# A change to a kernel

A Trainium2 kernel in raw Bass. Each change is traced through the code before it is run; then its result is given, and at the end why.

## The inputs

From the reference program:

~~~python
kernel_name = 'mk_gnn_resnorm_d4_gnn_r8_f2c5f4'
~~~

The reference program's inputs, by name, type and shape:

~~~text
x: float32 [12500, 64]
src: int32 [200000]
dst: int32 [200000]
edge_attr_64: float32 [200000, 64]
edge_type_8: int32 [200000]
edge_weight: float32 [200000]
L0_gnn_W_self: float32 [64, 64]
L0_gnn_W_neigh: float32 [64, 64]
L0_gnn_bias: float32 [64]
L1_gnn_W1: float32 [64, 64]
L1_gnn_b1: float32 [64]
L1_gnn_W2: float32 [64, 64]
L1_gnn_b2: float32 [64]
L2_gnn_W: float32 [64, 128]
L2_gnn_b: float32 [64]
L2_gnn_gamma: float32 [64]
L2_gnn_beta: float32 [64]
L3_gnn_W_self: float32 [64, 64]
L3_gnn_b_self: float32 [64]
L3_gnn_W: float32 [8, 64, 64]
L3_gnn_att_src: float32 [8, 64]
L3_gnn_att_dst: float32 [8, 64]
L3_gnn_bias: float32 [8, 64]
~~~

## The kernel

This version passes the check below. Parts that the changes do not touch are left out, as marked.

~~~python
import concourse.bass as bass
from concourse import mybir
from contextlib import ExitStack
N, E, D, R = 12500, 200000, 64, 8
P, S = 128, 8
GE = P * S
G = -(-E // GE)
EP = G * GE
Q = 4
IT = G // Q
W = 128
NW = -(-N // W)
NP = NW * W
FW = 32
# ... lines 15 to 20 left out
HROW = 72
T = EP // P
SG = G // 2
CH = 14
# ... lines 25 to 29 left out
LAG = 2 * CH + 4
BODY = 2 * CH
# ... lines 32 to 42 left out
def program(nc, x, src_p, dst_p, type_p, weight_p, dst_f, type_f, dst_c, dst_w, type_w, edge_attr, weights, out):
    f32, i32, i16, bf16 = mybir.dt.float32, mybir.dt.int32, mybir.dt.int16, mybir.dt.bfloat16
# ... lines 45 to 52 left out
    with ExitStack() as ctx:
        sb = lambda n, s, d=f32: ctx.enter_context(nc.sbuf_tensor(n, s, d))
        ps = lambda n, s: ctx.enter_context(nc.psum_tensor(n, s, f32))
        sem = lambda n: ctx.enter_context(nc.semaphore(n))
        ident, iota = sb("ident", [128, 128]), sb("iota", [128, W])
        fine_col, node_col = sb("fine_col", [128, NP // FW]), sb("node_col", [128, NW])
        half_col = sb("half_col", [128, 2 * NW])
        rel_col = sb("rel_col", [128, R])
        wt = {n: sb("w_" + n, [128 if n == "wcat" else s[0], s[1]]) for n, s in WEIGHTS}
        wn66, wj66 = sb("wn66", [D + 2, D + 2]), sb("wj66", [D + 2, D])
        wd65, wself2 = sb("wd65", [65, D]), sb("wself2", [2 * D, D])
        sdw, brow = sb("sdw", [2 * D, 2 * R]), sb("brow", [1, HROW])
        ident_b = sb("ident_b", [HROW + 1, HROW])
        eps_col, root_table = sb("eps_col", [128, 1]), sb("root_table", [128, NS_ROOTS])
        idx = sb("idx", [P, Q, S], i32)
        gat = sb("gat", [P, Q, S, HROW])
        ea = sb("ea", [P, Q, S, D])
        msg = sb("msg", [P, 2, S, HROW])
        oh = sb("oh", [P, 2, S, W])
# ... lines 72 to 78 stand in the diff
        deg = sb("deg", [128, NW])
        dtab = sb("dtab", [128, NW, 2 * R])
        win = sb("win", [1, 3, G + 1], i32)
# ... lines 82 to 89 stand in the diff
            size = 1
            for n in shape:
                size *= n
# ... lines 93 to 98 stand in the diff
        sd, self_w = sb("sd", [128, BT, 2 * R]), sb("self_w", [128, BT, R])
        bn, bnm = sb("bn", [D, 25, 6]), sb("bnm", [D, 6])
        trip_flat, scan_flat = trip[0:P, :], trip_s[0:P, :]
        dtab3 = trip_s[:, :].bitcast(bf16).rearrange("p (w v c k r) -> p w v c k r", w=NW, v=2, c=2, k=3)
        dtab_v = [dtab, part_of(sum_t, 9000, NW, 2 * R)]
        src_i, type_i, dst_i = [trip_flat.bitcast(i32)[:, k * T:(k + 1) * T] for k in range(3)]
        dstn_i = scan_flat.bitcast(i32)[:, 0:T + H]
        dst16 = scan_flat[:, 2 * T:2 * T + T // 2].bitcast(i16)
        stat_i = oh[0:SG, :, :, :].rearrange("p a s w -> p (a s w)")[:, 0:2 * GE].bitcast(i32)
# ... lines 108 to 115 left out
        hre = ea[:, :, :, :].rearrange("p q s d -> p (q s d)")[:, 0:2 * S * HROW]
        hre = hre.rearrange("p (u s c) -> p u s c", u=2, s=S)
# ... lines 118 to 125 left out
        any_score, any_self_row, any_type_i = any_cut[0], any_cut[1], any_cut[3].bitcast(i32)
        any_type, any_off, any_alpha = any_cut[4], any_cut[6], any_cut[7]
        any_mask, any_val = [sum_t[:, k * HE:(k + R) * HE].rearrange("p (r e) -> p r e", r=R) for k in (8, 16)]
        any_dst = drow[:, 0, 0:HE]
        any_max, any_self = dtab[:, :, 0:R], dtab[:, :, R:2 * R]
        any_den = part_of(trip_s, 0, NW, R)
        any_col = trip_s[:, NW * R:(NW + 1) * R].unsqueeze(1)
        any_row = ea[0:1, 0, :, :].rearrange("a s d -> a (s d)")[:, 0:HE]
        p_all = ps("p_all", [128, 4, 512])
        p_sum, p_tr = p_all[:, 0:2, :], p_all[:, 2:4, :]
        p_a, p_b = ps("p_a", [128, 2, 512]), ps("p_b", [128, 2, 512])
# ... lines 137 to 142 stand in the diff
        sd_bank = [p_sum[:, k, 0:(BT + 1 - k) // 2 * 2 * R].rearrange("p (t c) -> p t c", c=2 * R) for k in range(2)]
        y_bank = [p_a[:, 1, 0:4 * HROW].rearrange("p (t c) -> p t c", c=HROW),
                  p_b[:, 0, 0:3 * HROW].rearrange("p (t c) -> p t c", c=HROW)]
        s_load = [sem(f"s_load{k}") for k in range(4)]
# ... lines 147 to 149 left out
        s_key, s_keyst, s_zero = sem("s_key"), sem("s_keyst"), sem("s_zero")
# ... lines 151 to 156 left out
        s_pre, s_msg = sem("s_pre"), sem("s_msg")
# ... lines 158 to 163 left out
        s_near, s_scores, s_laid, s_evict = sem("s_near"), sem("s_scores"), sem("s_laid"), sem("s_evict")
        s_leaky = sem("s_leaky")
        s_gap, s_exp, s_parts, s_back = sem("s_gap"), sem("s_exp"), sem("s_parts"), sem("s_back")
        s_alpha, s_alphad, s_falls = sem("s_alpha"), sem("s_alphad"), sem("s_falls")
# ... lines 168 to 171 left out
        NS = 6
# ... lines 173 to 176 left out
        s_stage = {n: sem(f"s_stage{n}") for n in (0, 1, 2, 4, 5)}
        s_mid = {n: sem(f"s_mid{n}") for n in (1, 2, 3, 5)}
        s_act = {n: sem(f"s_act{n}") for n in (1, 2, 3, 4)}
        s_mm = [sem(f"s_mm{n}") for n in range(NS)]
        s_sqrt_in, s_sqrt = sem("s_sqrt_in"), sem("s_sqrt")
        roots_upto = {0: 0, 1: 2 * NB, 3: 3 * NB, 5: 4 * NB}
        s_y = {n: sem(f"s_y{n}") for n in (0, 1, 3, 4, 5)}
        s_yst = [sem(f"s_yst{u}") for u in range(2)]
        s_yfree = {n: sem(f"s_yfree{n}") for n in (0, 1, 3, 4, 5)}
        s_table = sem("s_table")
# ... lines 187 to 199 stand in the diff
        block = ctx.enter_context(nc.Block())
        class Chain:
            def __init__(self, eng, s):
                self.eng, self.s, self.n = eng, s, 0
# ... lines 204 to 217 left out
        def wait_for(eng, s, v):
            if isinstance(v, int):
                eng.wait_ge(s, v)
            else:
                wait_reg(eng, s, v)
# ... lines 223 to 244 left out
        def live(c):
            return c < 2 * BODY
        def slot_turn(it, c):
            return it * (BODY // Q) + c // Q
        def chunk_of(it, i):
            return it * 2 + (i // CH - 1), i % CH
        def group_windows(eng, table, g):
            v = eng.value_load(win[0:1, table, bass.ds(g, 1)], min_val=0, max_val=(NW * G << 16) - 1)
            return eng.snap((v >> 7) & 511), eng.snap((v & 127) + 1), eng.snap(v >> 16)
        def within(v, most):
            return nc.s_assert_within(v, 0, most, skip_runtime_bounds_check_because=(
                "a group's last window holds its largest dst, which is below NP"))
# ... lines 257 to 259 left out
        def two_step(eng, first, second):
            def snap(v):
                return v if isinstance(v, int) else eng.snap(v)
# ... lines 263 to 281 left out
        def of_group(buf, g):
            return buf[:, bass.ds(g, 1), :].rearrange("p a s -> p (a s)")
        def bc(ap, *shape):
            return ap.to_broadcast(list(shape))
        def by_tile(ap, width):
            return bc(ap.unsqueeze(2), P, S, width)
# ... lines 288 to 294 left out
        def _(sp):
            flat = "p g s -> p (g s)"
            sp.dma_start(stat_i, dst_f.rearrange("(a g e) -> g a e", a=2, g=SG)).then_inc(s_load[0], 16)
            sp.dma_start(dst_i, dst_p.rearrange(flat)).then_inc(s_load[1], 16)
            sp.dma_start(edge_w[:, 0:G, :].rearrange(flat), weight_p.rearrange(flat)).then_inc(s_load[2], 16)
# ... lines 300 to 304 left out
            for name, _ in WEIGHTS:
                sp.dma_start(wt[name][0:weights[name].shape[0], :], weights[name]).then_inc(s_wload, 16)
            sp.dma_start(wt["wcat"][D:2 * D, :], weights["wcat"]).then_inc(s_wload, 16)
            for k in range(2):
                sp.dma_start(wself2[half(k), :], weights["wself"]).then_inc(s_wload, 16)
            sp.wait_ge(s_prep, 1)
            sp.dma_start(wn66[0:D, 0:D], weights["wn"]).then_inc(s_patch, 16)
            sp.dma_start(ident_b[HROW:HROW + 1, :], brow[0:1, :]).then_inc(s_patch, 16)
            sp.dma_start(wd65[D:D + 1, :], weights["b2"]).then_inc(s_patch, 16)
# ... lines 314 to 325 left out
            def dense_io(n):
# ... lines 327 to 345 left out
                def give(u, it, b, last=False):
                    if n == 2:
                        return
                    wait = wait_reg if not isinstance(b, int) else (lambda e, s, v: e.wait_ge(s, v))
                    wait(sp, s_y[n], b + 1)
                    if n == 4:
                        wait(sp, s_act[n], b + 1)
# ... lines 353 to 431 left out
            def feed(it, i, lo):
                t = it * BODY + i
                a, lo_a = t - LAG, lo - LAG
# ... lines 435 to 453 left out
            with sp.If(out_of_order(sp)):
# ... lines 455 to 481 left out
                sp.wait_ge(s_zero, 3)
# ... lines 483 to 497 left out
                for k in range(3):
                    with sp.Fori(0, G) as g:
                        for h in range(2):
# ... lines 501 to 512 left out
                            if k == 2:
                                sp.dma_start(alpha_d[bass.ds(e, HE)].unsqueeze(0), any_row).then_inc(s_any_dma, 16)
                                sp.wait_ge(s_any_dma, 80)
                sp.dma_start(edge_w[:, 0:G, :], alpha_d.rearrange("(g p s) -> p g s", g=G, p=P)).then_inc(s_alphad, 16)
                for u in range(2):
                    sp.dma_start(gat[:, u, :, :].rearrange("p s c -> p (s c)"), he_d[u, :, :]).then_inc(s_held[u], 16)
# ... lines 519 to 527 left out
        def _(pool):
# ... lines 529 to 533 left out
            nc.gpsimd.iota(iota[:, :], pattern=[[1, W]], base=0, channel_multiplier=0, **exact).then_inc(s_const, 1)
# ... lines 535 to 540 left out
            nc.gpsimd.iota(rel_col[:, :], pattern=[[1, R]], base=0, channel_multiplier=0, **exact).then_inc(s_const, 1)
# ... lines 542 to 576 left out
        def _(act):
# ... lines 578 to 585 left out
            def stage_in(n, width):
                def copies(it, u, b):
                    wait_reg(act, s_mm[n], b + 1)
# ... lines 589 to 592 left out
                    nc.scalar.activation(xt[0:D, u, :], p_tr_flat[0:D, 0:BC], ACT.Copy).then_inc(s_stage[n], 1)
                return copies
            def take_turned(n, u, b):
# ... lines 596 to 598 left out
                nc.scalar.activation(xt[0:D, u, pairs:pairs + W], turn_bank[n][u][0:D, pairs:pairs + W], ACT.Copy)\
                    .then_inc(s_stage[n], 1)
            def roots(n, per):
                at = list(roots_upto).index(n)
# ... lines 603 to 607 left out
            def shared(n):
                at = list(roots_upto).index(n)
                nc.scalar.activation(root_table[:, at:at + 1], eps_col[:, 0:1], ACT.Sqrt)
            def stage0(it, u, b):
                wait_for(act, s_block, b + 1)
                copies0(it, u, b)
            copies0 = stage_in(0, D + 2)
            def pass0(it, c):
# ... lines 616 to 622 stand in the diff
                if j == 10:
                    square_root(0, b, 1, 2)
            def hidden_rows(u, b):
                wait_for(act, s_mid[1], b + 1)
                for h, bank in ((0, p_a), (1, p_b)):
                    ins = nc.scalar.activation(xt[0:D, u, h * HB:(h + 1) * HB], bank[0:D, 0, 0:HB], ACT.Relu,
                                               bias=wt["b1"][:, 0:1])
                ins.then_inc(s_act[1], 1)
            def pass1(it, c):
                j, b, u = block_of(it, c)
                if live(c):
                    t = it * BODY + c
                    wait_for(act, s_pre, t + 1)
                    nc.scalar.activation(msg[:, c % 2, :, 0:D], ea[:, c % Q, :, :], ACT.Relu).then_inc(s_msg, 1)
                    wait_for(act, s_msg, t + (G + 1))
# ... lines 638 to 644 left out
            def turn2(u, b):
                wait_for(act, s_mm[2], b + 1)
                wait_for(act, s_tr[2], b + 3)
                nc.scalar.activation(stage[0:D + 1, u, :], p_tr_flat[0:D + 1, 0:BC], ACT.Copy)\
# ... lines 649 to 655 stand in the diff
            def layers34():
                act.wait_ge(s_bn, 1)
                nc.scalar.activation(bnm[:, 2:3], bnm[:, 1:2], ACT.Sqrt, bias=eps_col[0:D, 0:1]).then_inc(s_bnr, 1)
                act.wait_ge(s_bn, 2)
                def scale_shift(it, u, b):
                    wait_reg(act, s_mid[3], b + 1)
                    nc.scalar.activation(stage[0:D, u, :], sum_t[0:D, nodes(b)], ACT.Identity,
                                         bias=bnm[:, 4:5], scale=bnm[:, 3:4]).then_inc(s_act[3], 1)
                two_step(act, scale_shift, roots(3, 1))
                act.wait_ge(s_zero, 1)
                def turned(it, u, b):
                    wait_reg(act, s_mm[4], b + 1)
                    take_turned(4, u, b)
                def even_tiles(it, u, b):
# ... lines 670 to 676 left out
                    act.sem_inc(s_act[4], 1)
                two_step(act, turned, even_tiles)
                act.wait_ge(s_zero, 2)
# ... lines 680 to 682 left out
                act.wait_ge(s_zero, 3)
# ... lines 684 to 688 left out
            def landed(it, i):
                q, t = i % Q, it * BODY + i
                wait_for(act, s_gat[q], it * (128 * BODY // Q) + 128 * (i // Q + 1 + 3 * IT))
                act.dma_start(he_d[bass.ds(t, 1), :, :].rearrange("a p e -> (a p) e"),
                              gat[:, q, :, :].rearrange("p s c -> p (s c)")).then_inc(s_hest[q], 16)
                nc.scalar.activation(score[0:P, bass.ds(t + 1, 1), 0, :].rearrange("p a s -> p (a s)"),
                                     gat[:, q, :, D], ACT.Copy).then_inc(s_scan_copy, 1)
            def weigh(it, i, lo_a):
                a, u = it * BODY + (i - LAG), i % 2
                if lo_a % CH == 0:
                    wait_for(act, s_alpha, it * 2 + ((i - LAG) // CH + 1))
                wait_for(act, s_held[u], it * (8 * BODY) + 16 * ((i - LAG) // 2 + 1))
# ... lines 701 to 709 stand in the diff
                wait_for(act, s_laid, k * 2 + 1)
                nc.scalar.activation(to_chunk(edge_s, H, GE), of_turned(p_tr_flat[0:CR, :]), ACT.Copy)
                nc.scalar.activation(to_chunk(edge_s, 0, H), of_turned(p_a[0:CR, 0, 0:H]), ACT.Copy)
                nc.scalar.activation(to_chunk(edge_s, H + GE, H), of_turned(p_a[0:CR, 0, H:2 * H]), ACT.Copy)\
                    .then_inc(s_evict, 1)
            def exponents(k):
                wait_for(act, s_gap, k * 2 + 1)
                nc.scalar.activation(edge_s[:, 0:L], edge_s[:, 0:L], ACT.Exp, scale=-1.0).then_inc(s_exp, 1)
                wait_for(act, s_gap, k * 2 + 2)
                nc.scalar.activation(self_s[:, H:H + GE], self_s[:, H:H + GE], ACT.Exp, scale=-1.0).then_inc(s_exp, 1)
            def store_and_weigh(it, i, lo):
                if LAG <= lo:
# ... lines 722 to 732 left out
            with act.If(out_of_order(act)):
# ... lines 734 to 737 left out
                with act.Fori(0, IT) as it:
                    for q in range(Q):
                        wait_reg(act, s_pre, it * Q + (q + 1))
                        nc.scalar.activation(msg[:, q % 2, :, 0:D], ea[:, q, :, :], ACT.Relu).then_inc(s_msg, 1)
                        wait_reg(act, s_msg, it * Q + (G + q + 1))
                        act.sem_inc(s_free[q], 1)
                def hidden(it, u, b):
# ... lines 745 to 748 left out
                    ins.then_inc(s_act[1], 1)
                two_step(act, hidden, roots(1, 1))
                with act.Fori(0, NI) as it:
                    for u in range(2):
                        b = act.snap(it * 2 + u)
                        wait_reg(act, s_mm[2], b + 1)
                        wait_reg(act, s_tr[2], b + 3)
                        nc.scalar.activation(stage[0:D + 1, u, :], p_tr_flat[0:D + 1, 0:BC], ACT.Copy)\
                            .then_inc(s_stage[2], 1)
                layers34()
                with act.Fori(0, IT) as it:
                    for q in range(Q):
                        t = act.snap(it * Q + q)
                        wait_reg(act, s_gat[q], it * 128 + 128 * (1 + 3 * IT))
                        act.dma_start(he_d[bass.ds(t, 1), :, :].rearrange("a p e -> (a p) e"),
                                      gat[:, q, :, :].rearrange("p s c -> p (s c)")).then_inc(s_hest[q], 16)
                        nc.scalar.activation(score[0:P, bass.ds(t + 1, 1), 0, :].rearrange("p a s -> p (a s)"),
                                             gat[:, q, :, D], ACT.Copy).then_inc(s_scan_copy, 1)
# ... lines 767 to 770 left out
                nc.scalar.activation(any_den, any_self, ACT.Exp).then_inc(s_exp, 1)
# ... lines 772 to 781 left out
        def _(pe):
            pe.wait_ge(s_const, 2)
            pe.wait_ge(s_cols, 1)
            for c in range(6):
                for a in range(2):
                    at, bank = (c % 2) * G + a * SG, p_b[0:1, 0, :] if c > 3 else p_a[0:1, c // 2, :]
# ... lines 788 to 796 left out
            nc.tensor.matmul(p_b[0:1, 1, 0:P], falls[:, 0:1], ident[0:P, 0:P], start=True, stop=True).then_inc(s_rows, 1)
# ... lines 798 to 811 left out
            def transposes(n, width, src):
                for t in range(BT):
                    ins = nc.tensor.transpose(p_tr[0:width, t // 4, (t % 4) * W:(t % 4 + 1) * W], src(t), ident[:, :])
                ins.then_inc(s_tr[n], 1)
            def tile(buf, u, t, k):
                return buf[0:k, u, t * W:(t + 1) * W]
            def turn_rows(n):
                def take(it, u, b):
                    wait_reg(pe, s_xs[u], it * 16 + 16 * (1 + NI * n))
                    wait_reg(pe, s_stage[n], b + 1)
                    transposes(n, D, lambda t: xs[:, u, t, :])
                return take
            def turn_pairs(n):
                def take(it, u, b):
                    wait_reg(pe, s_xs[u], it * 16 + 16 * (1 + NI * n))
                    wait_reg(pe, s_stage[n], b + 1)
# ... lines 828 to 833 left out
            def all_relations(n, u, b):
# ... lines 835 to 840 left out
                pe.sem_inc(s_mm[n], 1)
            def products0(it, u, b):
                wait_reg(pe, s_stage[0], b + 2)
# ... lines 844 to 849 left out
                ins.then_inc(s_mm[0], 1)
            def layer1(it, u, b):
                wait_reg(pe, s_xs[u], it * 16 + 16 * (1 + NI * 1))
                wait_reg(pe, s_stage[1], b + 1)
                transposes(1, D, lambda t: xs[:, u, t, :])
                wait_reg(pe, s_stage[1], b + 2)
# ... lines 856 to 860 left out
            def layer2(it, u, b):
                wait_reg(pe, s_act[1], b + 1)
# ... lines 863 to 865 left out
                ins.then_inc(s_mm[1], 1)
            def add_up(n, it, c, width, lhs):
                t = it * BODY + c
                if n < 2:
                    wait_for(pe, s_msg, t + (1 + G * n))
                else:
                    wait_for(pe, s_gat[c % Q], it * (128 * BODY // Q) + 128 * (c // Q + 1 + 2 * IT))
                for s in range(S):
                    if s % (S // 2) == 0:
                        wait_for(pe, s_oh[n][s // (S // 2)], t + 1)
                    ins = nc.tensor.matmul(p_sum[0:width, c % 2, 0:W], lhs(s), oh[:, c % 2, s, :],
                                           start=(s == 0), stop=(s == S - 1))
                ins.then_inc(s_agg[n], 1)
            def turn_block(n, it, c, u, b):
                wait_for(pe, s_xs[u], it * 16 + 16 * ((c - CH - SETTLE) // CH // 2 + 1 + NI * n))
                wait_for(pe, s_stage[n], b + 1)
                transposes(n, D, lambda t: xs[:, u, t, :])
            def pass0(it, c):
# ... lines 884 to 888 left out
                if j == 3:
                    wait_for(pe, s_stage[0], b + 2)
# ... lines 891 to 896 left out
                    ins.then_inc(s_mm[0], 1)
            def pass1(it, c):
# ... lines 899 to 903 left out
                if j == 3:
                    wait_for(pe, s_stage[1], b + 2)
                    wait_for(pe, s_xfree[1], b + 2)
                    for h, bank in ((0, p_a), (1, p_b)):
# ... lines 908 to 910 left out
                if j == 5:
                    wait_for(pe, s_act[1], b + 1)
                    for t in range(BT):
                        ins = nc.tensor.matmul(p_a[:, 0, t * D:(t + 1) * D], tile(xt, u, t, D + 1),
                                               wt["w2b"][:, :], start=True, stop=True)
# ... lines 916 to 928 stand in the diff
                    for h, bank in ((0, p_a), (1, p_b)):
                        nc.tensor.matmul(bank[0:D, 0, 0:HB], wd65[:, :], stage[0:D + 1, u, h * HB:(h + 1) * HB],
                                         start=True, stop=False)
# ... lines 932 to 937 stand in the diff
                with pe.Fori(0, NI) as it:
                    for u in range(2):
                        b = pe.snap(it * 2 + u)
                        wait_reg(pe, s_mid[3], b + 3)
                        wait_reg(pe, s_xfree[3], b + 1)
                        for t in range(BT):
                            ins = nc.tensor.transpose(p_b[:, u, t * D:(t + 1) * D], tile(xt, u, t, D), ident[0:D, 0:D])
                        ins.then_inc(s_mm[3], 1)
            layer3()
            def products4(it, u, b):
                wait_reg(pe, s_stage[4], b + 2)
# ... lines 949 to 955 left out
            def look(t):
                first, cnt, cum = group_windows(pe, 2, t)
                with pe.Fori(0, cnt) as k:
                    wait_reg(pe, s_oh[3][0], cum + k + 1)
                    w = within(first + k * 2, 2 * NW - 1)
                    table = dtab3.rearrange("p w v c k r -> p (w v) (c k r)")[:, bass.ds(w, 1), :]
                    table = table.rearrange("p a e -> p (a e)")
                    for s in range(S):
                        ins = nc.tensor.matmul(p_sum[:, 0, s * 6 * R:(s + 1) * 6 * R], oht_tile[:, :, s], table,
                                               start=True, stop=True)
# ... lines 966 to 972 stand in the diff
                ins.then_inc(s_agg[4], 1)
            def turned(to, some_wide, at, some):
                row = some_wide[:, at:at + CH, :].rearrange("p g r -> p (g r)")
                return nc.tensor.matmul(to, row, some, start=True, stop=True)
            def lay_scores(k):
                wait_for(pe, s_scores, k + 1)
# ... lines 979 to 981 left out
                for side, at, some in ((0, 0, ident[:, P - width:P]), (1, 2, ident[:, 0:width])):
                    for s in range(S):
                        o = side * H + s * width
                        ins = turned(p_a[0:CR, 0, o:o + width], wide[s], at, some)
                ins.then_inc(s_laid, 1)
            def lay_self(k):
                wait_for(pe, s_leaky, k + 1)
                for s in range(S):
                    ins = turned(p_tr_flat[0:CR, s * P:(s + 1) * P], wide_self[:, s, :, :], 0, ident[:, :])
                ins.then_inc(s_laid, 1)
# ... lines 992 to 997 left out
            def back_exponents(k):
                wait_for(pe, s_exp, k * 2 + 1)
                back(edge_s, 0)
            def back_sums(k):
                wait_for(pe, s_parts, k + 1)
                back(near_dst, S * CH).then_inc(s_back, 1)
# ... lines 1004 to 1017 left out
            with pe.If(out_of_order(pe)):
                pe.sem_inc(s_redo, 1)
                pe.wait_ge(s_go, 1)
                sum_pass(0, D + 2, lambda it, q: wait_reg(pe, s_msg, it * Q + (q + 1)), lambda q, s: msg[:, q % 2, s, 0:D + 2])
# ... lines 1022 to 1026 left out
                sum_pass(1, D, lambda it, q: wait_reg(pe, s_msg, it * Q + (G + q + 1)), lambda q, s: msg[:, q % 2, s, 0:D])
# ... lines 1028 to 1035 left out
                with pe.Fori(0, NI) as it:
                    for u in range(2):
                        b = pe.snap(it * 2 + u)
                        wait_reg(pe, s_act[2], b + 1)
                        wait_reg(pe, s_stage[2], b + 1)
                        transposes(2, D + 1, lambda t: xd[:, u, t, :])
                        wait_reg(pe, s_stage[2], b + 2)
# ... lines 1043 to 1048 left out
                        ins.then_inc(s_mm[2], 1)
# ... lines 1050 to 1058 left out
                sum_pass(5, HROW, lambda it, q: wait_reg(pe, s_msg, it * Q + (2 * G + q + 1)),
                         lambda q, s: msg[:, q % 2, s, :])
            def products5(it, u, b):
                wait_reg(pe, s_stage[5], b + 2)
# ... lines 1063 to 1073 left out
        def _(dve):
# ... lines 1075 to 1090 left out
            vec.memset(msg[:, :, :, D + 1], 1.0).then_inc(s_vconst, 1)
# ... lines 1092 to 1096 left out
            for table, shift in ((0, 5), (1, 7), (2, 6)):
                lo, steps = ends_i[:, 2, :], ends_i[:, 3, :]
# ... lines 1099 to 1113 left out
            for table in range(3):
                first, more, before, upto_g = (wrows[:, 2 * table, :], wrows[:, 2 * table + 1, :],
# ... lines 1116 to 1182 left out
            def sum_windows(n, width, g, first, cnt, cum):
                with dve.Fori(0, cnt) as k:
                    at = dve.snap(within(first + k * (W // FW), (NP - 1) // FW))
                    for h in range(2):
                        half_one_hot(0, g, at, h).then_inc(s_oh[n][h], 1)
# ... lines 1188 to 1190 left out
            def sum_pass(n, width, prepare, done=None):
# ... lines 1192 to 1194 left out
                with dve.Fori(0, IT) as it:
                    for q in range(Q):
                        g = it * Q + q
                        first, cnt, cum = group_windows(dve, 0, g)
# ... lines 1199 to 1203 left out
            def weighted(it, q, g):
# ... lines 1205 to 1207 left out
                vec.tensor_tensor(msg[:, q % 2, :, 0:D], gat[:, q, :, 0:D], by_tile(w, D), ALU.mult)\
                    .then_inc(s_msg, 1)
                wait_reg(dve, s_msg, it * Q + (q + 1))
# ... lines 1211 to 1228 left out
            at_group = {}
# ... lines 1230 to 1244 left out
            def loaded(n, it, c, u):
                wait_for(dve, s_xs[u], it * 16 + 16 * ((c - CH - SETTLE) // CH // 2 + 1 + NI * n))
            def add_up(n, it, c, width):
                t = it * BODY + (c - 1)
                if c % BODY == 0:
                    at_group[(c - 1) % 2] = within(group_windows(dve, 0, t)[0], (NP - 1) // FW)
                at = at_group[(c - 1) % 2]
                wait_for(dve, s_agg[n], t + 1)
                part = sum_t[0:width, bass.ds(at * FW, W)]
                return vec.tensor_tensor(part, part, p_sum[0:width, (c - 1) % 2, 0:W], ALU.add)
            def one_hots(n, it, c):
                t = it * BODY + c
                at = at_group[c % 2] = within(group_windows(dve, 0, t)[0], (NP - 1) // FW)
                g = t if isinstance(t, int) else dve.snap(t)
                for h in range(2):
                    half_one_hot(c % 2, g, at, h).then_inc(s_oh[n][h], 1)
# ... lines 1261 to 1264 left out
            def pass0(it, c):
                j, b, u = block_of(it, c)
                ch.start()
                if live(c):
                    t, q = it * BODY + c, c % Q
                    wait_for(dve, s_gat[q], it * (128 * BODY // Q) + 128 * (c // Q + 1))
                    w = of_group(edge_w, t)
                    vec.tensor_copy(msg[:, c % 2, :, D], w)
                    vec.tensor_tensor(msg[:, c % 2, :, 0:D], gat[:, q, :, 0:D], by_tile(w, D), ALU.mult)\
                        .then_inc(s_msg, 1)
# ... lines 1275 to 1280 stand in the diff
                        ins.then_inc(s_block, 1)
                        wait_for(dve, s_block, b + 1)
                    else:
                        ch(ins)
                elif j == 1:
                    vec.memset(r1[0:1, 0:1], 0.0).then_inc(s_block, 1)
                if j == 4:
                    wait_for(dve, s_mm[0], b + 3)
                    nb = bank(p_b, 0, D + 2)
                    ch.add(vec.tensor_copy(deg[:, bass.ds(b * BT, BT)], nb[:, :, D + 1]))
# ... lines 1291 to 1310 left out
            def pass1(it, c):
                j, b, u = block_of(it, c)
                ch.start()
                if live(c):
# ... lines 1315 to 1317 left out
                    vec.tensor_tensor(ea[:, q, :, :], ea[:, q, :, :], gat[:, q, :, 0:D], ALU.add).then_inc(s_pre, 1)
# ... lines 1319 to 1321 left out
                if j == 2:
                    wait_for(dve, s_tr[1], b + 1)
                    vec.tensor_tensor(stage[0:D, u, :], p_tr_flat[0:D, 0:BC], sum_t[0:D, nodes(b)], ALU.add)\
                        .then_inc(s_stage[1], 1)
                if j == 6:
                    wait_for(dve, s_mm[1], b + 3)
                    loaded(1, it, c, u)
                    ch(vec.tensor_tensor(yn, bank(p_a, 0, D), xs[:, u, :, :], ALU.add))
# ... lines 1330 to 1334 left out
                    normal_rows(1, 1, b, u)
            def pass2(it, c):
                j, b, u = block_of(it, c)
# ... lines 1338 to 1365 stand in the diff
                start_pass(n, width)
                behind_the_pass(dve, take)
            def finish(n, p):
                def residual(it, u, b):
                    ch.start()
                    wait_reg(dve, s_mm[n], b + 3)
# ... lines 1372 to 1376 left out
            def layers34():
# ... lines 1378 to 1390 left out
                def leaky(it, u, b):
                    wait_reg(dve, s_act[3], b + 1)
# ... lines 1393 to 1399 left out
                dve.sem_inc(s_zero, 1)
# ... lines 1401 to 1425 left out
                dve.sem_inc(s_zero, 1)
# ... lines 1427 to 1434 left out
                ch(vec.memset(trip_flat, 0.0))
                dve.sem_inc(s_zero, 1)
            layers34()
# ... lines 1438 to 1447 stand in the diff
                    ch2 = Chain(dve, s_vch)
                    ch2.start()
                    w = dve.snap(within(first + k * 2, 2 * NW - 1))
                    vec.tensor_scalar(oht[:, :], drow[:, u, :], half_col[:, bass.ds(w, 1)], None,
                                      ALU.is_equal).then_inc(s_oh[3][0], 1)
                    meanwhile()
                    wait_reg(dve, s_agg[3], cum + k + 1)
# ... lines 1455 to 1471 stand in the diff
            def add_sums(a, at):
                wait_for(dve, s_agg[4], a + 1)
                part = sum_t[0:HROW, bass.ds(at * FW, W)]
                ch(vec.tensor_tensor(part, part, p_b[0:HROW, 0, 0:W], ALU.add))
            mid = slice(H, H + GE)
            def widen(k):
                by_rel = lambda at, n, c, s, to: bc(score[0:P, bass.ds(k * CH + at, n), c, s:to].rearrange("p g s -> p s g")
                                                    .unsqueeze(3), P, to - s, n, R)
                ch.add(vec.tensor_copy(wide_most, by_rel(0, CH + 2, 0, 0, S - 1)))
                ch.add(vec.tensor_copy(wide_last, by_rel(0, CH + 2, 0, S - 1, S)))
                ch(vec.tensor_copy(wide_self, by_rel(1, CH, 1, 0, S)))
                dve.sem_inc(s_scores, 1)
# ... lines 1484 to 1488 left out
            def others(k):
                wait_for(dve, s_near, k * 32 + 32)
                ch(vec.tensor_scalar(best[:, 0:L], near_type_i[:, 0:L], own_rel[:, 0:1], -BREAK, ALU.not_equal, ALU.mult))
            def own_scores(k):
                wait_for(dve, s_evict, k + 1)
# ... lines 1494 to 1498 left out
                dve.sem_inc(s_leaky, 1)
                ch(vec.tensor_tensor(edge_s[:, 0:L], edge_s[:, 0:L], best[:, 0:L], ALU.add))
            def own_self(k):
                wait_for(dve, s_laid, k * 2 + 2)
# ... lines 1503 to 1514 left out
            def gaps(k):
                vec.scalar_tensor_tensor(out=edge_s[:, 0:L], in0=best[:, 0:L], scalar=-BREAK / 16, in1=edge_s[:, 0:L],
                                         op0=ALU.max, op1=ALU.subtract).then_inc(s_gap, 1)
                vec.scalar_tensor_tensor(out=self_s[:, mid], in0=best[:, mid], scalar=-BREAK / 16, in1=self_s[:, mid],
                                         op0=ALU.max, op1=ALU.subtract).then_inc(s_gap, 1)
            def factors(k):
                ch(vec.tensor_scalar(cont[:, 0:L + 1], cont[:, 0:L + 1], 1.0 / BREAK, 1.0, ALU.mult, ALU.add))
            def sum_so_far(k):
                wait_for(dve, s_exp, k * 2 + 1)
# ... lines 1524 to 1526 left out
                                          0.0, ALU.mult, ALU.max))
            def own_sums(k):
                wait_for(dve, s_exp, k * 2 + 2)
# ... lines 1530 to 1563 stand in the diff
                              13: (sum_of_all,)}
                    for piece in pieces.get(j, ()):
                        piece(k)
            behind_the_gather(dve, look_share_and_scan)
            ch.start()
            add_sums(G - 1, within(group_windows(dve, 0, G - 1)[0], (NP - 1) // FW))
            vec.memset(r1[:, :], 0.0).then_inc(s_sum[4], 1)
            def any_order(k):
                with dve.Fori(0, G) as g:
                    first, cnt, cum = group_windows(dve, 1, g)
# ... lines 1574 to 1616 left out
            def again(it, q, g):
# ... lines 1618 to 1621 left out
                alpha = of_group(edge_w, g)
                vec.tensor_tensor(msg[:, q % 2, :, D:HROW], toh[:, 0, :, :], by_tile(alpha, R), ALU.mult)
                vec.tensor_tensor(msg[:, q % 2, :, 0:D], gat[:, q % 2, :, 0:D], by_tile(alpha, D), ALU.mult)\
                    .then_inc(s_msg, 1)
                wait_reg(dve, s_msg, it * Q + (2 * G + q + 1))
                dve.sem_inc(s_again, 1)
            with dve.If(out_of_order(dve)):
# ... lines 1629 to 1636 left out
                with dve.Fori(0, NI) as it:
                    for u in range(2):
                        b = dve.snap(it * 2 + u)
                        ch.start()
                        wait_reg(dve, s_mm[0], b + 3)
# ... lines 1642 to 1658 left out
                def prepare1(it, q, g):
                    wait_reg(dve, s_gat[q], it * 128 + 128 * (1 + IT))
                    wait_reg(dve, s_ea[q], it * 16 + 16)
                    vec.tensor_tensor(ea[:, q, :, :], ea[:, q, :, :], gat[:, q, :, 0:D], ALU.add).then_inc(s_pre, 1)
                sum_pass(1, D, prepare1)
                def add_sums(it, u, b):
                    wait_reg(dve, s_tr[1], b + 1)
                    vec.tensor_tensor(stage[0:D, u, :], p_tr_flat[0:D, 0:BC], sum_t[0:D, nodes(b)], ALU.add)\
                        .then_inc(s_stage[1], 1)
# ... lines 1668 to 1671 left out
                def scale_rows(it, u, b):
# ... lines 1673 to 1675 left out
                    vec.tensor_copy(xd[:, u, :, D], dv)
                    vec.tensor_tensor(xd[:, u, :, 0:D], xs[:, u, :, :], bc(dv.unsqueeze(2), 128, BT, D), ALU.mult)\
                        .then_inc(s_act[2], 1)
                    wait_reg(dve, s_act[2], b + 1)
                    dve.sem_inc(s_xfree[2], 1)
                def keep_h(it, u, b):
                    wait_reg(dve, s_mm[2], b + 3)
                    vec.tensor_copy(sum_t[0:D, nodes(b, HB)], p_a[0:D, u, 0:HB])
                    vec.tensor_copy(sum_t[0:D, nodes(b, HB, HB)], p_b[0:D, u, 0:HB]).then_inc(s_mid[2], 1)
                two_step(dve, scale_rows, keep_h)
                layers34()
                dve.wait_ge(s_table, 4)
# ... lines 1688 to 1694 stand in the diff
                ch(vec.memset(dtab[:, :, :], NO_EDGE))
                any_order(0)
                ch.start()
                ch(vec.tensor_tensor(any_max, any_max, any_self, ALU.max))
                ch(vec.tensor_tensor(any_self, any_self, any_max, ALU.subtract))
                dve.sem_inc(s_again_exp, 1)
                dve.wait_ge(s_exp, 1)
# ... lines 1702 to 1711 left out
            vec.memset(stage[D:HROW + 1, :, :], 1.0).then_inc(s_sum[5], 1)
# ... lines 1713 to 1761 left out
def kernel(**inputs):
# ... lines 1763 to 1773 left out
    grouped = lambda a: a.reshape(G, P, S).transpose(1, 0, 2)
# ... lines 1775 to 1802 left out
~~~

## The check

Each version is built for the chip and then run in the instruction-level simulator with its race detector on. The run must end, and the outputs must be finite and agree with the reference within bounds. A version can fail by a data race, a semaphore race, a deadlock, NaN or inf, wrong values, a read of memory that it has not written, or a refusal by the build. The simulator fills memory that was never written with NaN and refuses most reads of bytes that still belong to an earlier tile.

## Change 1, to the kernel above

~~~diff
--- before.py
+++ after.py
@@ -72,7 +72,8 @@
         dstf, edge_w, typef = [sb(n, [P, G + 1, S]) for n in ("dstf", "edge_w", "typef")]
         trip, trip_s = sb("trip", [128, T * 3]), sb("trip_s", [128, T * 3])
         drow, oht = sb("drow", [128, 2, GE], i16), sb("oht", [128, S * W], bf16)
-        toh, sel, sel2 = sb("toh", [P, 2, S, R]), sb("sel", [P, S, 2, 3 * R]), sb("sel2", [P, S, 2])
+        toh, share = sb("toh", [P, CH, S, R]), sb("share", [P, 2, CH, S, R])
+        sel, sel2 = sb("sel", [P, S, 2, 3 * R]), sb("sel2", [P, S, 2])
         own_rel, own_group = sb("own_rel", [CR, 1]), sb("own_group", [CR, CH])
         rec = sb("rec", [P, S * CH])
         sum_t = sb("sum_t", [128, NP + W - FW])
@@ -82,8 +83,7 @@
         falls, falls_i = sb("falls", [P, 2]), sb("falls_i", [1, 1], i32)
         ones_col = sb("ones_col", [128, 1])
         ends_g, ends_i = sb("ends_g", [SG, 2, 2]), sb("ends_i", [SG, 4, 2], i32)
-        wcols, wrows, wones = sb("wcols", [SG, 6, 2]), sb("wrows", [1, 8, G]), sb("wones", [1, G])
-        wint = sb("wint", [1, 3, G], i32)
+        wcols = sb("wcols", [SG, 6, 2])
         xs, xt = sb("xs", [128, 2, BT, D]), sb("xt", [128, 2, BC])
         work = sb("work", [128, 4 * LB])
         def part_of(buf, at, *shape):
@@ -93,6 +93,9 @@
             flat, names = buf[:, at:at + size], "abc"[:len(shape)]
             return flat.rearrange(f"p ({' '.join(names)}) -> p {' '.join(names)}", **dict(zip(names, shape)))
         xd = part_of(work, 0, 2, BT, D + 1)
+        once = ea[0:1, :, :, :].rearrange("p q s d -> p (q s d)")
+        wrows, wones = once[:, 0:8 * G].rearrange("p (c g) -> p c g", c=8), once[:, 8 * G:9 * G]
+        wint = drow[0:1, :, :].rearrange("p u e -> p (u e)").bitcast(i32)[:, 0:3 * G].rearrange("p (c g) -> p c g", c=3)
         ya, yb = part_of(work, 910, BT, D), part_of(work, 1358, BT, D)
         yo, stage = part_of(work, 1806, 2, BT, D), part_of(work, 2702, 2, BC)
         r1, r2 = sb("r1", [128, BT]), sb("r2", [128, BT])
@@ -137,6 +140,7 @@
         p_tr_flat = p_tr[:, :, :].rearrange("p a c -> p (a c)")
         cont = p_all[0:CR, 1:4, :].rearrange("p a c -> p (a c)")[:, 0:LB]
         numbers = p_b[0:P, 1, 512 - W:512]
+        relations = p_b[0:P, 1, 512 - W:512 - W + R]
         turn_bank = {4: [p_tr[:, 0, :], p_tr[:, 1, :]], 5: [p_a[:, 0, :], p_b[:, 1, :]]}
         h_bank = {4: [p_a[:, 0, :], p_a[:, 1, :], p_b[:, 0, :], p_b[:, 1, :]],
                   5: [p_sum[:, 0, :], p_sum[:, 1, :], p_tr[:, 0, :], p_tr[:, 1, :]]}
@@ -187,13 +191,12 @@
         s_bn, s_bnr = sem("s_bn"), sem("s_bnr")
         s_h, s_hc = [[sem(f"{n}{k}") for k in range(4)] for n in ("s_h", "s_hc")]
         s_sd, s_block, s_redo, s_go = sem("s_sd"), sem("s_block"), sem("s_redo"), sem("s_go")
-        s_more = sem("s_more")
         s_self = sem("s_self")
         s_vch, s_pch = sem("s_vch"), sem("s_pch")
         s_turn = sem("s_turn")
         every_pass = [*s_idx, *s_gat, *s_free, *s_ea, *s_hest, *s_held, s_pre, s_msg, *s_oh[0], *s_oh[1], *s_oh[2],
                       *s_oh[3], *s_oh[5], *s_agg, *s_sum.values(), s_scan_copy, *s_drow, s_drused, s_shifted,
-                      s_near, s_scores, s_laid, s_evict, s_leaky, s_gap, s_exp, s_parts, s_back, s_alpha, s_more, s_zero,
+                      s_near, s_scores, s_laid, s_evict, s_leaky, s_gap, s_exp, s_parts, s_back, s_alpha, s_zero,
                       *s_xs, *s_xfree, *s_tr.values(), *s_stage.values(), *s_mid.values(), *s_act.values(), *s_mm,
                       s_sqrt_in, s_sqrt, *s_y.values(), *s_yst, *s_yfree.values(), s_table, s_bn, s_bnr,
                       *s_h, *s_hc, s_sd, s_block]
@@ -616,7 +619,7 @@
                 j, b, u = block_of(it, c)
                 if c == 0:
                     shared(0)
-                if j == 2:
+                if j == 1:
                     stage0(it, u, b)
                 if j == 6:
                     square_root(0, b, 0, 2)
@@ -649,7 +652,7 @@
                     .then_inc(s_stage[2], 1)
             def pass2(it, c):
                 j, b, u = block_of(it, c)
-                if j == 3:
+                if j == 1:
                     turn2(u, b)
             for take in (pass0, pass1, pass2):
                 behind_the_pass(act, take)
@@ -701,9 +704,10 @@
                 if lo_a >= 2:
                     wait_for(act, s_agg[4], a - 1)
                 for s in range(S):
-                    ins = nc.scalar.activation(msg[:, u, s, 0:D], hre[:, u, s, 0:D], ACT.Identity,
-                                               scale=edge_w[:, bass.ds(a, 1), s])
-                ins.then_inc(s_msg, 1)
+                    nc.scalar.activation(msg[:, u, s, 0:D], hre[:, u, s, 0:D], ACT.Identity,
+                                         scale=edge_w[:, bass.ds(a, 1), s])
+                nc.scalar.activation(msg[:, u, :, D:HROW], share[:, (i - LAG) // CH % 2, lo_a % CH, :, :], ACT.Copy)\
+                    .then_inc(s_msg, 1)
             to_chunk = lambda buf, at, n: buf[:, at:at + n].rearrange("q (p s) -> q p s", s=S)
             of_turned = lambda bank: bank.rearrange("q (s p) -> q p s", s=S)
             def evict_scores(k):
@@ -916,13 +920,7 @@
                     ins.then_inc(s_mm[1], 1)
             def pass2(it, c):
                 j, b, u = block_of(it, c)
-                if live(c):
-                    add_up(2, it, c, D, lambda s: gat[:, c % Q, s, 0:D])
-                if j == 2:
-                    wait_for(pe, s_act[2], b + 1)
-                    wait_for(pe, s_stage[2], b + 1)
-                    transposes(2, D + 1, lambda t: xd[:, u, t, :])
-                if j == 4:
+                if j == 3:
                     wait_for(pe, s_stage[2], b + 2)
                     wait_for(pe, s_mid[2], b + 2)
                     wait_for(pe, s_block, b + (1 + NB))
@@ -932,6 +930,12 @@
                         ins = nc.tensor.matmul(bank[0:D, 0, 0:HB], wj66[:, :], sum_t[0:D + 2, nodes(b, HB, h * HB)],
                                                start=False, stop=True)
                     ins.then_inc(s_mm[2], 1)
+                if live(c):
+                    add_up(2, it, c, D, lambda s: gat[:, c % Q, s, 0:D])
+                if j == 1:
+                    wait_for(pe, s_act[2], b + 1)
+                    wait_for(pe, s_stage[2], b + 1)
+                    transposes(2, D + 1, lambda t: xd[:, u, t, :])
             for take in (pass0, pass1, pass2):
                 behind_the_pass(pe, take)
             def layer3():
@@ -966,7 +970,6 @@
                     ins.then_inc(s_agg[3], 1)
             def aggregate(a, u):
                 wait_for(pe, s_msg, a + (2 * G + 1))
-                wait_for(pe, s_more, a + 1)
                 for s in range(S):
                     ins = nc.tensor.matmul(p_b[0:HROW, 0, 0:W], msg[:, u, s, :], oh[:, u, s, :],
                                            start=(s == 0), stop=(s == S - 1))
@@ -1275,6 +1278,8 @@
                     one_hots(0, it, c)
                     wait_for(dve, s_msg, t + 1)
                     dve.sem_inc(s_free[q], 1)
+                if j == 2:
+                    wait_for(dve, s_stage[0], b + 2)
                 if 1 <= c <= 2 * BODY:
                     ins = add_up(0, it, c, D + 2)
                     if j == 1:
@@ -1338,28 +1343,29 @@
                 ch.start()
                 if live(c):
                     one_hots(2, it, c)
+                if j == 3:
+                    wait_for(dve, s_mm[2], b + 3)
                 if 1 <= c <= 2 * BODY:
                     ins = add_up(2, it, c, D)
-                    if j == 1:
+                    if j == 2:
                         ins.then_inc(s_block, 1)
                         wait_for(dve, s_block, b + (1 + NB))
                     else:
                         ch(ins)
                     dve.sem_inc(s_free[(c - 1) % Q], 1)
-                elif j == 1:
+                elif j == 2:
                     vec.memset(r1[0:1, 0:1], 0.0).then_inc(s_block, 1)
-                if j == 1:
+                if j == 0:
                     loaded(2, it, c, u)
                     wait_for(dve, s_tr[2], b + 1)
                     dv = deg[:, bass.ds(b * BT, BT)]
                     vec.tensor_copy(xd[:, u, :, D], dv)
                     vec.tensor_tensor(xd[:, u, :, 0:D], xs[:, u, :, :], bc(dv.unsqueeze(2), 128, BT, D), ALU.mult)\
                         .then_inc(s_act[2], 1)
-                if j == 2:
+                if j == 1:
                     wait_for(dve, s_act[2], b + 1)
                     dve.sem_inc(s_xfree[2], 1)
-                if j == 5:
-                    wait_for(dve, s_mm[2], b + 3)
+                if j == 4:
                     vec.tensor_copy(sum_t[0:D, nodes(b, HB)], p_a[0:D, 0, 0:HB])
                     vec.tensor_copy(sum_t[0:D, nodes(b, HB, HB)], p_b[0:D, 0, 0:HB]).then_inc(s_mid[2], 1)
             for n, width, take in ((0, D + 2, pass0), (1, D, pass1), (2, D, pass2)):
@@ -1438,10 +1444,12 @@
             dve.wait_ge(s_table, 4)
             ch.add(vec.tensor_copy(numbers, iota[0:P, :]))
             ch(vec.memset(sum_t[0:HROW, :], 0.0))
-            def look(t, u, loaded, meanwhile):
+            def own_relations(to, groups, first):
+                kinds = typef[:, bass.ds(first, groups), :].rearrange("p g s -> p (g s)")
+                return vec.tensor_tensor(to.rearrange("p g s r -> p (g s) r"), bc(kinds.unsqueeze(2), P, groups * S, R),
+                                         bc(relations.unsqueeze(1), P, groups * S, R), ALU.is_equal)
+            def look(t, u, loaded, meanwhile, at_chunk):
                 first, cnt, cum = group_windows(dve, 2, t)
-                ch(vec.tensor_tensor(toh[:, 0, :, :], by_tile(of_group(typef, t), R),
-                                     bc(rel_col[0:P, :].unsqueeze(1), P, S, R), ALU.is_equal))
                 wait_for(dve, s_drow[u], loaded)
                 wait_for(dve, s_scan_copy, t + 1)
                 with dve.Fori(0, cnt) as k:
@@ -1455,17 +1463,12 @@
                     ch2(vec.tensor_tensor(
                         sel[:, :, :, :].rearrange("p s c (k r) -> p s (c k) r", k=3),
                         p_sum[0:P, 0, 0:S * 6 * R].rearrange("p (s c r) -> p s c r", s=S, c=6),
-                        bc(toh[:, 0, :, :].unsqueeze(2), P, S, 6, R), ALU.mult))
+                        bc(toh[:, at_chunk, :, :].unsqueeze(2), P, S, 6, R), ALU.mult))
                     ch2(vec.tensor_reduce(out=sel2[:, :, :], in_=sel[:, :, :, :], op=ALU.add, axis=AX.X))
                     part = score[0:P, bass.ds(t + 1, 1), :, :].rearrange("p a c s -> p s (a c)")
                     ch2(vec.tensor_tensor(part, part, sel2[:, :, :], ALU.add))
                 dve.sem_inc(s_drused, 1)
                 ch.start()
-            def shares(a, u):
-                ch(vec.tensor_tensor(toh[:, 1, :, :], by_tile(of_group(typef, a), R),
-                                     bc(rel_col[0:P, :].unsqueeze(1), P, S, R), ALU.is_equal))
-                vec.tensor_tensor(msg[:, u, :, D:HROW], toh[:, 1, :, :], by_tile(of_group(edge_w, a), R), ALU.mult)\
-                    .then_inc(s_more, 1)
             def one_hot(a, u, at):
                 for h in range(2):
                     half_one_hot(u, a, at, h)
@@ -1530,34 +1533,45 @@
                 ch(vec.tensor_tensor(near_dst[:, mid], near_dst[:, mid], self_s[:, mid], ALU.add))
                 vec.scalar_tensor_tensor(out=near_dst[:, mid], in0=near_type_i[:, mid], scalar=own_rel[:, 0:1],
                                          in1=near_dst[:, mid], op0=ALU.is_equal, op1=ALU.mult).then_inc(s_parts, 1)
-            def weights(k):
+            def weights(k, side):
                 wait_for(dve, s_back, k + 1)
                 ch(vec.reciprocal(rec[:, :], p_a[0:P, 1, S * CH:2 * S * CH]))
                 grouped = lambda v: v.rearrange("p (s g) -> p g s", s=S)
-                vec.tensor_tensor(edge_w[:, bass.ds(k * CH, CH), :], grouped(p_a[0:P, 1, 0:S * CH]), grouped(rec[:, :]),
-                                  ALU.mult).then_inc(s_alpha, 1)
+                ch(vec.tensor_tensor(edge_w[:, bass.ds(k * CH, CH), :], grouped(p_a[0:P, 1, 0:S * CH]), grouped(rec[:, :]),
+                                     ALU.mult))
+                each = lambda v: v.rearrange("p g s r -> p (g s) r")
+                alpha = edge_w[:, bass.ds(k * CH, CH), :].rearrange("p g s -> p (g s)")
+                ch(own_relations(share[:, side, :, :, :], CH, k * CH))
+                vec.tensor_tensor(each(share[:, side, :, :, :]), each(share[:, side, :, :, :]),
+                                  bc(alpha.unsqueeze(2), P, CH * S, R), ALU.mult).then_inc(s_alpha, 1)
                 wait_for(dve, s_alpha, k + 1)
             def look_share_and_scan(it, i, lo):
                 t, u = it * BODY + i, i % 2
                 a, lo_a = t - LAG, lo - LAG
                 ch.start()
+                fresh = i < 2 and (not isinstance(it, int) or t >= G - BODY)
                 if lo_a >= 1:
-                    add_sums(a - 1, within(group_windows(dve, 0, a - 1)[0], (NP - 1) // FW))
-                if lo_a >= 0:
-                    shares(a, u)
+                    if fresh:
+                        at_group[(i - LAG - 1) % BODY] = within(group_windows(dve, 0, a - 1)[0], (NP - 1) // FW)
+                    add_sums(a - 1, at_group[(i - LAG - 1) % BODY])
+                k, j = chunk_of(it, i)
+                if j == 0 and lo < G:
+                    ch(own_relations(toh, CH, t))
                 ahead = lambda: None
                 if 0 <= lo_a + 1 < G:
                     at = within(group_windows(dve, 0, a + 1)[0], (NP - 1) // FW)
+                    at_group[(i - LAG + 1) % BODY] = at
                     ahead = lambda: one_hot(a + 1, 1 - u, at)
                 if lo < G:
-                    look(dve.snap(t) if not isinstance(it, int) else t, u, it * (8 * BODY) + 16 * (i // 2 + 1), ahead)
+                    look(dve.snap(t) if not isinstance(it, int) else t, u, it * (8 * BODY) + 16 * (i // 2 + 1), ahead, j)
                 else:
                     ahead()
                 k, j = chunk_of(it, i)
                 if 2 * CH <= lo < G + 2 * CH:
-                    for at_step, piece in ((0, own_sums), (2, weights)):
-                        if j == at_step:
-                            piece(k - 1)
+                    if j == 0:
+                        own_sums(k - 1)
+                    if j == 2:
+                        weights(k - 1, (i // CH - 2) % 2)
                 if CH <= lo < G + CH:
                     pieces = {1: (widen,), 3: (others,), 4: (own_scores,), 5: (own_self,), 6: (with_self,), 7: (breaks,),
                               8: (most_so_far,), 9: (most_of_all,), 10: (gaps,), 11: (factors,), 12: (sum_so_far,),
@@ -1688,7 +1702,9 @@
                 with dve.Fori(0, G // 2) as it:
                     for u in range(2):
                         ch.start()
-                        look(dve.snap(it * 2 + u), u, it * 16 + 16, lambda: None)
+                        t = dve.snap(it * 2 + u)
+                        ch(own_relations(toh[:, 0:1, :, :], 1, t))
+                        look(t, u, it * 16 + 16, lambda: None, 0)
                 vec.memset(r1[:, :], 0.0).then_inc(s_sum[4], 1)
                 ch.start()
                 dve.wait_ge(s_alphad, 32)
~~~

### Trace

1. Hunks in order.
 - `toh` becomes [P,14,8,8] and `share` [P,2,14,8,8] is new.
 - `wrows`, `wones` and `wint` become views of `ea` and `drow`.
 - `relations` is a view of `numbers` in `p_b` bank 1.
 - `s_more` is removed.
 - ACT: stage0 and turn2 move to j == 1; `weigh` now also writes msg columns D:HROW.
 - PE: pass2 is reordered; `aggregate` loses `wait_for(pe, s_more, a + 1)`.
 - DVE: pass0 and pass2 get earlier waits; `own_relations` is new, `shares` is gone, `weights` fills `share`, `at_group` caches windows, and the redo `look` is adapted.

2. Space. `toh` grows from 512 to 3584 bytes and `share` adds 7168, so 10240 more. Removed are 6272 + 784 + 2352 = 9408. The net growth is 832 bytes per partition; the total cannot be formed from the printed lines.

3. Views. `once` holds 4*8*64 = 2048 floats and 9*196 = 1764 are used. `wint` needs 588 int32, and `drow` holds 2048 int16, which is 1024 int32. Both fit. The loads that reuse `ea` and `drow` are in left-out lines, so that order stays unjudged.

4. `own_relations`. `kinds` is in SBUF and `relations` in PSUM, so one tensor input comes from PSUM, which is legal. Who writes `relations`? `ch.add(vec.tensor_copy(numbers, iota[0:P, :]))` puts 0..127 there, so its first 8 columns hold 0..7, and the `ch(` that follows waits. During the gather, the printed PE lines write `p_b` bank 0, `p_a` and `p_all`, not `p_b` bank 1. The main path closes.

5. Redo path. `layer3` writes `p_b[:, u, t * D:(t + 1) * D]`; with BT = 7 (4 + 3 in `y_bank`) and u = 1 this covers columns 0..447, over `relations` at 384..391. No printed line rewrites `numbers` before the redo's `look`. This would give wrong types, but only under `dve.If(out_of_order(dve))`. Whether the check's inputs enter it is not printed; window sums per group suggest sorted dst. It is a possible second fault.

6. Pass2. For a block, DVE writes xd at j = 0 and increments s_act[2]; PE transposes at j = 1; ACT turns at j = 1; DVE raises s_block at j = 2; PE multiplies at j = 3 before its `add_up`. DVE at j = 3 issues `one_hots` and then waits `s_mm[2]`. Can this cycle? The PE block at j = 3 needs s_stage (ACT j = 1), s_mid (DVE j = 4 of the block before) and s_block (DVE j = 2). All precede, so there is no cycle.

7. Pass0. DVE at j = 2 waits `s_stage[0], b + 2` after its `one_hots`. ACT's stage0 waits `s_block`, raised by DVE at j = 1. PE's step-j = 2 `add_up` has its one-hots before that wait. PE's turn is in left-out lines, but it must precede the j == 3 products. No printed line gives a cycle.

8. `share` sides. `weights(k-1)` uses (i//14 - 2) % 2, and `weigh` uses (i-32)//14 % 2. Chunk 0 is written at i = 30 with side 0 and read from i = 32 with side 0. Chunk 1 is written at 44, side 1, and read from 46. Chunk 2 overwrites side 0 at i = 58; chunk 0's last reader is a = 13 at i = 45. By i = 58 DVE's `add_sums(25)` has waited `s_agg[4]` >= 26, which follows those ACT reads through s_msg. It closes.

9. Readiness of `share`. `weigh` waits `s_alpha` at `lo_a % CH == 0` for the chunk number plus one, and the last `share` multiply carries that increment. The chunk's edge_w write is earlier, behind `ch`. It closes.

10. `at_group`. Step lo_a = -1 (i = 31) stores key 0 for group 0; step i = 33 reads key (33-33)%28 = 0. For i = 0 and 1 in a dynamic trip `fresh` recomputes. It closes.

11. The removed wait. Old `shares(a, u)` ran on DVE after `add_sums(a - 1)`, whose `ch(` waits for its own completion, and after `one_hot(a)` in the step before. So `s_more >= a + 1` told PE two further things: that `p_b[0:HROW, 0, 0:W]` had been read for a-1, and that `oh[:, u]` for a was written. The new `aggregate` keeps only `wait_for(pe, s_msg, a + (2 * G + 1))`, an ACT increment. Does s_msg carry those two orders?

12. ACT's `weigh(a)` waits `s_alpha` once per chunk, `s_held` (a load), and `wait_for(act, s_agg[4], a - 1)`, which means `aggregate(a-2)` finished. None of them says that DVE has read the result of a-1. `one_hot` calls `half_one_hot(u, a, at, h)` with no increment, so no semaphore of its own tells PE of it.

13. Does another wait cover it? While lo < G = 196, `look(t)` on PE waits `s_oh[3][0]`, raised by DVE in the same step after `add_sums(a-1)` and after the previous step's `one_hot(a)`. If PE looks before aggregating, that orders both; the order is in left-out lines.

14. The drain, lo = 196..227, a = 164..195. DVE takes `else: ahead()`, so no `s_oh[3]` increment occurs and no look exists for PE. Take a = 190, lo = 222, past G + CH = 210, so the score pieces have ended too. When `aggregate(188)` completes, s_agg = 189. ACT may run `weigh(190)`, which needs s_agg >= 189, while PE runs `aggregate(189)`. PE finishes 189 and raises s_agg to 190. DVE's step 190 now reads p_b bank 0 in `add_sums(189)`. PE meets s_msg for 190 and writes the same columns with `start=True`. Nothing printed orders that read before that write.

15. The same place for `oh`: `one_hot(190)` runs on DVE in step 189 after `add_sums(188)`, which waits `s_agg[4]` >= 189, the same event that releases ACT's `weigh(190)`. PE's matmul on `oh[:, 0]` then waits on ACT and itself, not on DVE's write. That is a second unordered pair.

16. Could PE's left-out step body (lines 1004 to 1017) add a wait on DVE? The change does not touch it, and no printed per-group DVE increment remains in the drain for it to wait on. The Trainium skill on PSUM says that a TensorE write and a VectorE read on one bank and quadrant at once collide and must be guarded by semaphore.

17. Weighing. The unordered `p_b` bank 0 access and the `oh` access in the drain lie on the main path and do not depend on the input order. The redo damage of step 5 needs the `out_of_order` branch to be entered and comes later. The passes and `share` close. The forecast is a data race between PE's `aggregate` and DVE, with the left-out PE step as the remaining doubt.

Verdict before the run: it fails with a data race (chance of passing: 20 in 100).

### Result

The version failed with a data race.

~~~text
RaceCondition: Single-core race (core 0)
READ(oh) without proper synchronization with prior op WRITE(oh) which is DVE instruction #4872, but this READ is only synchronized with DVE instructions through #4871.
Prior Instruction I-40848 : DVE TensorScalarPtr out=[dt.float32@oh_set:[[2048, 128], [1, 512]]] in=[dt.float32@dstf_set+1312:[[1576, 128], [1, 4], [0, 128]], dt.float32@fine_col_set:R[DVE_tmp_40855][[392, 128], [1, 1]], dt.float32@p_b_set+896:[[1024, 128], [0, 4], [1, 128]]] op0=AluOpType.subtract reverse0=False op1=AluOpType.is_equal reverse1=False apply_transpose=False is_tensor_scalar_addr=False is_scalar_tensor_tensor=True is_tensor_tensor_scan=False negate_second_output=False 
Current Instruction I-20499 :  PE Matmult wait:S[s_msg]>=557 out=[dt.float32@p_b_set:[[1024, 72], [1, 128]]] in=[dt.float32@oh_set:[[2048, 128], [1, 128]], dt.float32@msg_set:[[1152, 128], [1, 72]]] start_tensor_calc=True stop_tensor_calc=False tile_size=(128, 128) tile_position=(0, 0) 
~~~

## Trying a fix

Steps 11 and 15 found it: PE's wait `s_msg>=557` is `aggregate(164)`, the drain's first; `oh` write #4872 is `one_hot(164)`. Removing `s_more` set it off; a DVE signal after `add_sums(a - 1)` orders `oh` and `p_b`. Step 5's redo look needs `rel_col` back.

~~~diff
--- before.py
+++ after.py
@@ -192,4 +192,5 @@
         s_h, s_hc = [[sem(f"{n}{k}") for k in range(4)] for n in ("s_h", "s_hc")]
         s_sd, s_block, s_redo, s_go = sem("s_sd"), sem("s_block"), sem("s_redo"), sem("s_go")
+        s_more = sem("s_more")
         s_self = sem("s_self")
         s_vch, s_pch = sem("s_vch"), sem("s_pch")
@@ -197,5 +198,5 @@
         every_pass = [*s_idx, *s_gat, *s_free, *s_ea, *s_hest, *s_held, s_pre, s_msg, *s_oh[0], *s_oh[1], *s_oh[2],
                       *s_oh[3], *s_oh[5], *s_agg, *s_sum.values(), s_scan_copy, *s_drow, s_drused, s_shifted,
-                      s_near, s_scores, s_laid, s_evict, s_leaky, s_gap, s_exp, s_parts, s_back, s_alpha, s_zero,
+                      s_near, s_scores, s_laid, s_evict, s_leaky, s_gap, s_exp, s_parts, s_back, s_alpha, s_more, s_zero,
                       *s_xs, *s_xfree, *s_tr.values(), *s_stage.values(), *s_mid.values(), *s_act.values(), *s_mm,
                       s_sqrt_in, s_sqrt, *s_y.values(), *s_yst, *s_yfree.values(), s_table, s_bn, s_bnr,
@@ -971,4 +972,5 @@
             def aggregate(a, u):
                 wait_for(pe, s_msg, a + (2 * G + 1))
+                wait_for(pe, s_more, a + 1)
                 for s in range(S):
                     ins = nc.tensor.matmul(p_b[0:HROW, 0, 0:W], msg[:, u, s, :], oh[:, u, s, :],
@@ -1555,4 +1557,6 @@
                         at_group[(i - LAG - 1) % BODY] = within(group_windows(dve, 0, a - 1)[0], (NP - 1) // FW)
                     add_sums(a - 1, at_group[(i - LAG - 1) % BODY])
+                if lo_a >= 0:
+                    dve.sem_inc(s_more, 1)
                 k, j = chunk_of(it, i)
                 if j == 0 and lo < G:
@@ -1704,5 +1708,6 @@
                         ch.start()
                         t = dve.snap(it * 2 + u)
-                        ch(own_relations(toh[:, 0:1, :, :], 1, t))
+                        ch(vec.tensor_tensor(toh[:, 0, :, :], by_tile(of_group(typef, t), R),
+                                             bc(rel_col[0:P, :].unsqueeze(1), P, S, R), ALU.is_equal))
                         look(t, u, it * 16 + 16, lambda: None, 0)
                 vec.memset(r1[:, :], 0.0).then_inc(s_sum[4], 1)
~~~

DVE raises `s_more` once per group, after `ch` has seen `add_sums(a - 1)` complete; the previous step's `one_hot(a)` lies earlier in its queue. `aggregate(a)` waits for a + 1, so both pairs close, with the counts of the version that passed and no new cycle: DVE needs only `aggregate(a - 1)` first. The semaphore existed before, and no tile grows. A later fault in the drain or the output remains possible, but the printed lines show none. Chance of passing: 85 in 100.

The patched version passed the check.

The pass confirms that the restored `s_more` edge cures the reported race; the patched version was not run on a chip. It gives up the removal of `s_more`, and PE again waits for `add_sums(a - 1)`, as the shared `p_b` bank requires. No run tested the `rel_col` hunk alone: "needs `rel_col` back" rests on left-out redo lines. That `ch` waits for completion rests on its left-out body. The sentence that DVE raises `s_more` after `add_sums(a - 1)` holds from a = 1 on: for a = 0 the code calls no `add_sums`, and only `one_hot(0)` of the step before has to be ordered.

## Why change 1 failed

The deciding rule comes from the Trainium skill's architecture overview: each engine has its own instruction stream, and only semaphores order one engine after another. Before the change, `shares` raised `s_more` on DVE and `aggregate` awaited it in every step, the drain included. A chip can be harmed: late DVE work lets PE read stale `oh`, or overwrite or collide on the `p_b` bank (not run).

The trace in hindsight. The forecast of a data race was right. Step 15 named the `oh` pair that the run reported, and steps 11, 12 and 14 found the lost edge and the drain in which it shows. Recounted, the drain a = 164..195 and the `s_agg[4]` >= 189 for `weigh(190)` hold.

Steps 13 and 16 rested on left-out PE lines. The result settles the doubt of step 16 for a = 164: no hidden wait covers `oh` there. That the first report is at 164, not earlier, supports step 13. The `p_b` pair of step 14 was not named by the message; the restored wait orders it too.

Step 5's redo doubt remains open. The patched version goes back to `rel_col` in the redo's `look`, but the passing check settles nothing about a redo that it may not enter.

To carry over. When a semaphore is removed, for instance because its producer moves to another engine, list every other write and read which that semaphore also ordered, and see that some wait still orders each of them in every step, the drain included, where neighbouring waits such as the look's no longer run.
